# A change to a kernel

A Trainium2 kernel in raw Bass. Each change is traced through the code before it is run; then its result is given, and at the end why.

## The inputs

The reference program's inputs, by name, type and shape:

~~~text
x: float32 [2, 256, 256]
ctx_768: float32 [2, 4096, 192]
mask_BxS_bf1: bool [2, 256]
mask_BxS2_bf1: bool [2, 4096]
L0_xattn_Wq: float32 [256, 256]
L0_xattn_bq: float32 [256]
L0_xattn_Wk: float32 [192, 256]
L0_xattn_bk: float32 [256]
L0_xattn_Wv: float32 [192, 256]
L0_xattn_bv: float32 [256]
L0_xattn_Wo: float32 [256, 256]
L0_xattn_bo: float32 [256]
L0_attn_Uq: float32 [8, 32, 32]
L0_attn_Vq: float32 [8, 32, 32]
L0_attn_bq: float32 [8, 32]
L0_attn_Uk: float32 [8, 32, 32]
L0_attn_Vk: float32 [8, 32, 32]
L0_attn_bk: float32 [8, 32]
L0_attn_Uv: float32 [8, 32, 32]
L0_attn_Vv: float32 [8, 32, 32]
L0_attn_bv: float32 [8, 32]
L0_ffn_gate_w: float32 [16, 256]
L0_ffn_w1: float32 [16, 256, 128]
L0_ffn_w3: float32 [16, 256, 128]
L0_ffn_w2: float32 [16, 128, 256]
L1_xattn_Wq: float32 [256, 128]
L1_xattn_Wk: float32 [192, 128]
L1_xattn_Wv: float32 [192, 256]
L1_xattn_W_film_in: float32 [256, 512]
L1_xattn_b_film_in: float32 [512]
L1_xattn_W_film_out: float32 [256, 512]
L1_xattn_b_film_out: float32 [512]
L1_xattn_g_norm_in: float32 [256]
L1_xattn_b_norm_in: float32 [256]
L1_xattn_g_norm_out: float32 [256]
L1_xattn_b_norm_out: float32 [256]
L1_xattn_g_ffn: float32 [256]
L1_xattn_b_ffn: float32 [256]
L1_xattn_W1: float32 [256, 1024]
L1_xattn_b1: float32 [1024]
L1_xattn_W2: float32 [1024, 256]
L1_xattn_b2: float32 [256]
L1_xattn_log_dt: float32 [256]
L1_xattn_A_re: float32 [256, 64]
L1_xattn_A_im: float32 [256, 64]
L1_xattn_C_re: float32 [256, 64]
L1_xattn_C_im: float32 [256, 64]
L1_xattn_D_skip: float32 [256]
L1_xattn_mod_gate: float32 []
L1_attn_W_Q: float32 [8, 256, 32]
L1_attn_W_K: float32 [8, 256, 32]
L1_attn_W_V: float32 [8, 256, 32]
L1_attn_W_G: float32 [256, 256]
L1_attn_W_O: float32 [256, 256]
L1_attn_gn_weight: float32 [256]
L1_attn_gn_bias: float32 [256]
L1_ffn_W: float32 [32, 256, 256]
L1_ffn_b: float32 [32, 256]
L1_ffn_ids: int32 [8]
L1_ffn_weights: float32 [8]
~~~

## The kernel

This version passes the check below. Parts that the changes do not touch are left out, as marked.

~~~python
import math
import numpy as np
import concourse.bass as bass
from concourse import mybir
F32 = mybir.dt.float32
BF16 = mybir.dt.bfloat16
F32R = mybir.dt.float32r
I32 = mybir.dt.int32
U8 = mybir.dt.uint8
BYTES = {F32: 4, F32R: 4, BF16: 2, I32: 4, U8: 1}
ALU = mybir.AluOpType
ACT = mybir.ActivationFunctionType
AX = mybir.AxisListType
P = 128
D = 256
DC = 192
DCM = DC - P
NB = 2
S = 256
T = NB * S
NT = T // P
S2 = 4096
H0, D0 = 16, 16
BLK = 512
NBB = S2 // BLK
NBLK = NB * NBB
NH = NB * H0
NCH = S2 // P
VW = D0 + 1
NSTK = 3
STACK = ((0, 0, 0), (D0, 1, 0), (2 * D0 + 1, 0, 1))
# ... lines 32 to 37 left out
    def up(self, ins, by=1):
        self.n += by
        return ins.then_inc(self.sem, by)
    def at(self, n):
        return self.sem, self.base + n
class Steps:
    def __init__(self, eng, own):
        self.eng, self.own, self.last = eng, own, None
    def do(self, ins, flag=None):
        flag = flag or self.own
        flag.up(ins)
        self.last = flag
# ... lines 50 to 52 left out
    def then(self, ins, flag=None):
# ... lines 54 to 71 left out
def build(nc, ins, out):
    pe, act, dve, pool, sp = nc.tensor, nc.scalar, nc.vector, nc.gpsimd, nc.sync
    END = nc.sbuf_usable_end // 32 * 32
    marks, flags, idle = [], [], []
    spot = [-(-nc.sbuf_base // 32) * 32]
    def sb(name, shape, dt=F32):
        size = -(-math.prod(shape[1:]) * BYTES[dt] // 32) * 32
        spot[0] += size
        assert spot[0] <= END, (name, spot[0] - END)
        return nc.alloc_sbuf_tensor_at(name, shape, dt, offset=spot[0] - size)
    def phase_begins(at=None):
        marks.append(spot[0])
        spot[0] = spot[0] if at is None else at
# ... lines 85 to 87 left out
        spot[0] = marks.pop()
        idle.extend((f.sem, f.base + f.n) for f in flags.pop())
    def flag(name):
        f = Flag(*idle.pop(0)) if idle else Flag(nc.alloc_semaphore(name), 0)
        flags[-1].append(f)
        return f
# ... lines 94 to 97 left out
    def row(name):
        return ins[name].rearrange("(a n) -> a n", a=1)
    def halves(name):
        return ins[name].rearrange("(k p) n -> p k n", p=P)
    phase_begins()
    bank = nc.alloc_psum_tensor("bank", [P, 8, 512], F32)
    ident = sb("ident", [P, P])
# ... lines 105 to 108 left out
    xn = sb("xn", [P, NT, D])
    xT = sb("xT", [P, 2, T])
# ... lines 111 to 116 left out
    turned, xT_made = flag("turned"), flag("xT_made")
    proj_made, x_added = flag("proj_made"), flag("x_added")
    vec = Steps(dve, flag("vec"))
# ... lines 120 to 129 left out
        ident_made.up(pool.affine_select(out=ident[:, :], in_=ident[:, :], compare_op=ALU.not_equal, fill=1.0,
                                         base=0, pattern=[[-1, P]], channel_multiplier=1))
# ... lines 132 to 152 left out
    def turn_tensor(src, banks=(0, 1)):
        for kt in range(2):
            for i in range(NT):
                t = pe.transpose(bank[:, banks[kt], i * P:(i + 1) * P], src(i, kt), ident[:, :])
            turned.up(t)
    def turn_scalar(k, banks=(0, 1)):
        for kt in range(2):
            act.wait_ge(*turned.at(2 * k + kt + 1))
            xT_made.up(act.copy(xT[:, kt, :], bank[:, banks[kt], :]))
    def project_tensor(srcT, w, bias, first_bank):
        for i in range(NT):
            for kt in range(2):
                t = pe.matmul(bank[:, first_bank + i, 0:D], srcT[:, kt, i * P:(i + 1) * P], w[:, kt, :],
                              start=(kt == 0), stop=(kt == 1 and bias is None))
            if bias is not None:
                t = pe.matmul(bank[:, first_bank + i, 0:D], ones[0:1, 0:P], bias, start=False, stop=True)
            proj_made.up(t)
    def add_vector(k, first_bank):
        for i in range(NT):
            dve.wait_ge(*proj_made.at(NT * k + i + 1))
            vec.do(dve.tensor_tensor(x[:, i, :], bank[:, first_bank + i, 0:D], x[:, i, :], ALU.add), x_added)
    def tokens_of(a):
        return lambda i, kt: a[:, i, kt * P:(kt + 1) * P]
    NSTATE, LA, LB = 64, 32, 8
    W2S = 2 * NSTATE
    HALVINGS = 10
    LATER = END - 2 * S2 * 4 - 4 * 4 * DC * 4
    below = spot[0]
    spot[0] = LATER
    Bp = [sb(f"Bp{c}", [P, 4, LB, 32]) for c in "ri"]
    spot[0] = END - 2 * S2 * 4
    Ap = [sb(f"Ap{c}", [P, 4, LA, 32]) for c in "ri"]
    spot[0] = below
# ... lines 186 to 258 left out
    k_parts_d = nc.dram_tensor("k_parts_d", [NB * D, 2, S2], F32).ap()
# ... lines 260 to 269 left out
    def keys_sync():
# ... lines 271 to 278 left out
        for name, at, n in WEIGHTS:
# ... lines 280 to 283 left out
        for n in range(NBLK):
# ... lines 285 to 287 left out
            cols = slice(blk * BLK, (blk + 1) * BLK)
# ... lines 289 to 306 left out
    def keys_scalar():
# ... lines 308 to 328 left out
        for n in range(NBLK):
# ... lines 330 to 341 left out
            if n in (3, 4):
                act.wait_ge(*turned.at(n - 2))
# ... lines 344 to 406 left out
    def keys_tensor():
# ... lines 408 to 416 left out
        def turn_tokens(kt):
            if kt == 0:
                pe.wait_ge(*ln_made.at(4))
            else:
                pe.wait_ge(*xT_made.at(1))
# ... lines 422 to 424 left out
        def queries(mt):
            pe.wait_ge(*wq_in.at(32))
            pe.wait_ge(*xT_made.at(2))
            if mt:
                pe.wait_ge(*q_taken.at(1))
            for kt in range(2):
                t = pe.matmul(bank[:, 7, :], wq[:, kt, mt * P:(mt + 1) * P], xT[:, kt, :], start=(kt == 0), stop=(kt == 1))
# ... lines 432 to 437 left out
        for n in range(NBLK):
# ... lines 439 to 444 left out
            for m, at in ((0, 0), (1, P), (2, 2 * D)):
                if n:
                    pe.wait_ge(*kl_done.at(3 * (n - 1) + m + 1))
                for k, (w, c) in enumerate(products):
                    t = pe.matmul(bank[:, 2 + m, :], w[:, at:at + P], c[:, :], start=(k == 0), stop=(k == 4))
                k_made.up(t)
            for q in range(BLK // P):
# ... lines 452 to 454 left out
                for k, (w, c) in enumerate(products):
# ... lines 456 to 466 left out
    NP_, HALF_P = NH // 2, P // 2
# ... lines 468 to 470 left out
    ks = [sb(f"ks{j}", [P, S2], F32R) for j in range(2)]
    qs = [sb(f"qs{j}", [P, S], F32R) for j in range(3)]
# ... lines 473 to 486 stand in the diff
    key_in = [[flag(f"key_in{j}{q}") for q in range(4)] for j in range(2)]
    query_in = [flag(f"query_in{j}") for j in range(3)]
# ... lines 489 to 495 stand in the diff
        m, u = p + 1 + (j + LEAD) // 16, (j + LEAD) % 16
        return steps_of(m, u) if m < NP_ else [(NP_ - 1, "rows")] * (m == NP_ and u == 0)
    def beside(p, j):
        return ahead(p, j) + [(p - 1, "sums")] * (j == 4 and p > 0)
    passing = [what for u in range(16) for what in steps_of(0, u)]
    passing += [what for u in range(LEAD) for what in steps_of(1, u)]
    for p in range(NP_):
        for j in range(16):
            passing += beside(p, j)
    passing += [(NP_ - 1, "sums")]
    place = {what: at for at, what in enumerate(passing)}
    def powers_pool():
# ... lines 508 to 544 left out
        keep(Ap[0][:, :, 0, :], AR)
        keep(Ap[1][:, :, 0, :], AI)
        keep(Bp[0][:, :, 1, :], a[0][:, :])
        keep(Bp[1][:, :, 1, :], a[1][:, :])
        gps.then(pool.memset(Bp[0][:, :, 0, :], 1.0))
        gps.then(pool.memset(Bp[1][:, :, 0, :], 0.0))
        def square(cur):
            z, y = zz[cur], zz[1 - cur]
            cmul(y[0][:, :], y[1][:, :], z[0][:, :], z[1][:, :], z[0][:, :], z[1][:, :],
                 *(q[:, 0, 0:4, :].rearrange("p a g -> p (a g)") for q in (s1, s2)))
            return 1 - cur
        def extend(pw, m, cur):
            zb = [q[:, :].rearrange("p (q a g) -> p q a g", q=4, a=1).to_broadcast([P, 4, min(m, LA // 4), 32]) for q in zz[cur]]
            for lo in range(0, m, LA // 4):
                n = min(m, LA // 4)
                cmul(pw[0][:, :, m + lo:m + lo + n, :], pw[1][:, :, m + lo:m + lo + n, :],
                     pw[0][:, :, lo:lo + n, :], pw[1][:, :, lo:lo + n, :],
                     zb[0], zb[1], s1[:, :, 0:n, :], s2[:, :, 0:n, :])
        cur = 0
        for m in (2, 4):
            cur = square(cur)
            extend(Bp, m, cur)
        for m in (1, 2, 4, 8, 16):
# ... lines 568 to 573 stand in the diff
                sp.wait_ge(*st_made.at(UNITS * (p - 2)))
            for a in range(2):
                query_in[p % 3].up(sp.dma_start(qs[p % 3][HALF_P * a:HALF_P * a + NROW, :].bitcast(F32),
                                                q_stack_d[2 * p + a]), 16)
# ... lines 578 to 602 stand in the diff
            if u == 0:
                pe.wait_ge(*query_in[p % 3].at(32 * (p // 3 + 1)))
                if p < 2:
                    pe.wait_ge(*kones_in[p].at(32))
            if u % 4 == 0:
                pe.wait_ge(*key_in[p % 2][c // 2].at(96 * (p // 2 + 1)))
            if at >= 2:
                pe.wait_ge(*max_read.at(at - 1))
            for a in range(2):
                rows = slice(HALF_P * a, HALF_P * a + NROW)
                t = pe.matmul(bank[:, 2 * (at % 2) + a, :], qs[p % 3][rows, qt * P:(qt + 1) * P],
                              ks[p % 2][rows, c * 512:(c + 1) * 512], start=True, stop=True)
            max_made.up(t)
        def turn_rows(p):
            at = place[p, "rows"]
            pe.wait_ge(*nmax_made.at(p + 1))
            pe.wait_ge(*max_read.at(at - 1))
            for qt in range(2):
                t = pe.transpose(bank[:, 2 * (at % 2), qt * P:(qt + 1) * P], nmax[:, qt, :], ident[:, :])
            max_made.up(t)
        def add_quarters(p):
            at = place[p, "sums"]
            pe.wait_ge(*oT_copied.at(p + 1))
            pe.wait_ge(*max_read.at(at - 1))
            for a in range(2):
                for qt in range(2):
                    t = pe.matmul(bank[:, 2 * (at % 2), (2 * a + qt) * 32:(2 * a + qt) * 32 + VW],
                                  oT[:, a * S + qt * P:a * S + (qt + 1) * P], fold[:, :], start=True, stop=True)
            max_made.up(t)
        def scores(p, j):
            at = UNITS * p + 2 * j
            if j == 0:
                pe.wait_ge(*max_read.at(place[p, "rows"] + 1))
            if at >= 2:
                pe.wait_ge(*p_made.at(at - 1))
            for c in range(2):
                k0 = (2 * j + c) * P
                for a in range(2):
                    rows = slice(HALF_P * a, HALF_P * a + NROW)
                    t = pe.matmul(bank[:, 4 + (at + a) % 3, c * S:(c + 1) * S], ks[p % 2][rows, k0:k0 + P],
# ... lines 643 to 645 left out
        def weigh(p, g, a):
            at = UNITS * p + 4 * g
            b, h = p // (H0 // 2), 2 * p % H0 + a
# ... lines 649 to 651 left out
            for c in range(4):
                t = pe.matmul(bank[32 * c:32 * c + VW, 7, a * S:(a + 1) * S], V[:, b * NCH + 4 * g + c, h, :],
                              pT[:, (at + 2 * (c // 2) + a) % 8, c % 2 * S:(c % 2 + 1) * S],
                              start=(g == 0 and a == 0), stop=(g == G - 1 and a == 1))
            pv_made.up(t)
# ... lines 657 to 660 left out
                max_step(p, u)
        def weigh_half(step):
# ... lines 663 to 668 stand in the diff
            pass_on(*passing[at])
        for p in range(NP_):
            for j in range(16):
                scores(p, j)
                for what in ahead(p, j):
                    pass_on(*what)
# ... lines 675 to 690 stand in the diff
                                          ones[0:1, :].rearrange("p (a n) -> p a n", a=1).to_broadcast([1, 8, 512])), 16)
        def exps(p, u):
            at = UNITS * p + u
            act.wait_ge(*st_made.at(at + 1))
            if at >= 8:
                act.wait_ge(*pv_made.at(2 * (at // 4 - 2) + 1 + at % 2))
            p_made.up(act.activation(pT[:, at % 8, :], bank[:, 4 + at % 3, :], ACT.Exp))
        def sum_out(p):
            act.wait_ge(*pv_made.at(16 * (p + 1)))
            if p:
                act.wait_ge(*max_made.at(place[p - 1, "sums"] + 1))
            oT_copied.up(act.copy(oT[:, :], bank[:, 7, :]))
        for p in range(NP_):
            for u in range(UNITS):
                exps(p, u)
# ... lines 706 to 712 stand in the diff
            dve.wait_ge(*max_made.at(at + 1))
            b0 = 2 * (at % 2)
            max_read.up(dve.tensor_reduce(rmax[p % 2][:, :, qt, c], bank[:, b0:b0 + 2, :], AX.X, ALU.max))
            if u == 15:
                dve.wait_ge(*max_read.at(at + 1))
                nmax_made.up(dve.tensor_reduce(nmax[:, :, :].rearrange("p t (a m) -> p a t m", a=2)[:, :, :, MAX_ROW],
                                               rmax[p % 2][:, :, :, :], AX.X, ALU.max, negate=True))
        def copy_rows(p):
            at = place[p, "rows"]
            dve.wait_ge(*max_made.at(at + 1))
            for a in range(2):
# ... lines 724 to 741 stand in the diff
            fold_made.up(dve.tensor_copy(fold[32 * q:32 * q + 32, :], ident[0:32, 0:VW]))
        dve.wait_ge(*nmax_zeroed.at(1))
        for p, u in passing:
# ... lines 745 to 759 stand in the diff
    HA, DA = 8, 32
    NU = 2 * NT
# ... lines 762 to 781 left out
    sA = sb("sA", [P, HA, S])
# ... lines 783 to 791 left out
    def low_sync():
# ... lines 793 to 795 left out
        for k, c in enumerate("qk"):
            lowb_in.up(sp.dma_start(lowb[:, k, :], ins["L0_attn_b" + c].rearrange("(m h) d -> (h d) m", m=2)), 16)
        lowb_in.up(sp.dma_start(lowbv[:, 0, :], ins["L0_attn_bv"].rearrange("h d -> (h d)").rearrange("(a n) -> a n", a=1)
                                .to_broadcast([P, D])), 16)
# ... lines 800 to 802 left out
        for k, n in enumerate(("in", "out")):
            film_w_in.up(sp.dma_start(film[:, k, :, :], halves("L1_xattn_W_film_" + n)), 16)
# ... lines 805 to 811 left out
    def low_tensor():
# ... lines 813 to 824 left out
        for m in range(2):
            pe.wait_ge(*xT_made.at(5 + m))
# ... lines 827 to 898 left out
    def low_vector():
# ... lines 900 to 933 left out
        def divide(u):
            i, m = u // 2, u % 2
            dve.wait_ge(*oA_made.at(u + 1))
            o = bank[:, 4 + 2 * m, 0:256].rearrange("p (h d) -> p h d", h=4)
            vec.then(dve.reciprocal(rA[:, :], o[:, :, DA]))
            vec.then(dve.tensor_tensor(oA[:, :, :], o[:, :, 0:DA],
                                       rA[:, :].rearrange("p (h a) -> p h a", a=1).to_broadcast([P, 4, DA]), ALU.mult), oA_read)
            vec.then(dve.tensor_tensor(x[:, i, m * P:(m + 1) * P], x[:, i, m * P:(m + 1) * P],
                                       oA[:, :, :].rearrange("p h d -> p (h d)"), ALU.add))
# ... lines 943 to 968 left out
        flag(n) for n in ("gate_in", "gw_turned", "gwT_made", "lg_made", "nm_made", "prob_made", "gu_made", "gate_done",
                          "hid_done", "y_made", "y_added"))
# ... lines 971 to 984 left out
    def moe_tensor():
        pe.wait_ge(*film_w_in.at(64))
        for kt in range(2):
# ... lines 988 to 993 left out
        for kt in range(2):
# ... lines 995 to 997 left out
        pe.wait_ge(*xT_made.at(8))
# ... lines 999 to 1011 left out
        def up(e):
            j = e % 2
            pe.wait_ge(*w_in[e % 4].at(48 * (e // 4 + 1)))
            if e >= 2:
                pe.wait_ge(*hid_done.at(e - 1))
            for k in range(2):
                for kt in range(2):
                    t = pe.matmul(bank[:, 2 * j + k, :], w13[e % 4][:, k, kt, :], xT[:, kt, :], start=(kt == 0), stop=(kt == 1))
            gu_made.up(t)
# ... lines 1021 to 1107 left out
    H1, D1, KTOP = 4, 32, 32
    MASK_ROW = 3 * D1
    NROW1 = MASK_ROW + 1
    NTL, NGRP = NB * 2 * H1, NB * 2
    xkeep_d = nc.dram_tensor("xkeep_d", [2, P, NT, D], F32).ap()
    K_d = nc.dram_tensor("K_d", [S, D], F32).ap()
# ... lines 1114 to 1119 left out
    K1s = [sb(f"K1s{h}", [P, S2], F32R) for h in range(H1)]
    ahead_top = spot[0]
    spot[0] = ahead_top - H1 * S2 * 4
    tabs = sb("tabs", [P, 4, 2, S])
# ... lines 1124 to 1135 left out
    assert spot[0] <= ahead_top
    spot[0] = ahead_top
    qs1 = sb("qs1", [P, NB * H1, S], F32R)
    total = [sb("total0", [P, S2])]
    work = [sb(f"work{i}", [P, S2]) for i in range(3)]
    prepared = spot[0]
    spot[0] = prepared - S2 * 4
    xt_, xh_, norm_in = sb("xt_", [P, NT, D]), sb("xh_", [P, NT, D]), sb("norm_in", [P, 2, D])
    assert spot[0] <= prepared
    spot[0] = LATER + 2 * 4 * LB * 32 * 4
    wq1, wq3 = sb("wq1", [P, 2, P]), sb("wq3", [P, 2 * H1, 3, D1])
    assert spot[0] <= END - 2 * S2 * 4
    spot[0] = prepared
    k1_in = [[flag(f"k1_in{h}{k}") for k in range(4)] for h in range(H1)]
    wq1_in, norm_in_in, wq3_made, qone_made, q1_made, q1_high, q1_low, xh_made1, x_kept = (flag(n) for n in (
        "wq1_in", "norm_in_in", "wq3_made", "qone_made", "q1_made", "q1_high", "q1_low", "xh_made1", "x_kept"))
    def load_keys1(b, h, k):
        cols = slice(k * 1024, (k + 1) * 1024)
        r = slice(b * P + h * D1, b * P + (h + 1) * D1)
# ... lines 1155 to 1160 stand in the diff
            load_keys1(0, 0, k)
        for k, n in enumerate(("g_norm_in", "b_norm_in")):
            norm_in_in.up(sp.dma_start(norm_in[:, k, :], row("L1_xattn_" + n).to_broadcast([P, D])), 16)
        for h in range(1, H1):
# ... lines 1165 to 1167 left out
        for k, a in enumerate((xt_, xh_)):
            x_kept.up(sp.dma_start(xkeep_d[k], a[:, :, :]), 16)
    def prep_pool():
# ... lines 1171 to 1173 left out
        wq3_made.up(pool.tensor_scalar(wq3[:, :, :, :], wq1[:, :, :].rearrange("p k (h a d) -> p (k h) a d", h=H1, a=1)
                                       .to_broadcast([P, 2 * H1, 3, D1]), 1.0, 0.0, ALU.mult, ALU.add))
        pool.wait_ge(*norm_in_in.at(32))
        pool.wait_ge(*wq3_made.at(1))
        pool.wait_ge(*ln_made.at(4 * 5))
        xh_made1.up(pool.tensor_tensor(xh_[:, :, :], xh_[:, :, :], norm_in[:, 0:1, :].to_broadcast([P, NT, D]), ALU.mult))
# ... lines 1180 to 1185 stand in the diff
        pe.wait_ge(*xT_made.at(10))
        for h in range(H1):
            for kt in range(2):
                t = pe.matmul(bank[0:MASK_ROW, 4 + h, :], wq3[:, kt * H1 + h, :, :].rearrange("p a d -> p (a d)"), xT[:, kt, :],
                              start=(kt == 0), stop=(kt == 1))
            q1_made.up(t)
# ... lines 1192 to 1197 stand in the diff
            q1_high.up(act.activation(qs1[0:MASK_ROW, h:NB * H1:H1, :], bank[0:MASK_ROW, 4 + h, :].rearrange("p (b s) -> p b s", b=NB),
                                      ACT.Identity, scale=1.0 / math.sqrt(D1)))
    def prep_vector():
# ... lines 1201 to 1203 left out
        low = slice(2 * D1, MASK_ROW)
        for h in range(H1):
            dve.wait_ge(*q1_high.at(h + 1))
            q1_low.up(dve.scalar_tensor_tensor(qs1[low, h:NB * H1:H1, :], bank[low, 4 + h, :].rearrange("p (b s) -> p b s", b=NB),
                                               1.0 / math.sqrt(D1), qs1[low, h:NB * H1:H1, :], ALU.mult, ALU.subtract))
# ... lines 1209 to 1211 left out
    NQ = 8
# ... lines 1213 to 1229 left out
    assert spot[0] <= LATER, spot[0] - LATER
    spot[0] = LATER
    cn = [sb(f"cn{j}", [P, 4, DC]) for j in range(NCN)]
# ... lines 1233 to 1239 stand in the diff
    cn_in = [flag(f"cn_in{j}") for j in range(NCN)]
    s_made, s_taken, sel, over_made, over_summed, over_in, exact, picked = (flag(n) for n in (
        "s_made", "s_taken", "sel", "over_made", "over_summed", "over_in", "exact", "picked"))
    lsum_made, ebias_made, added, below_made, e_summed = (flag(n) for n in (
        "lsum_made", "ebias_made", "added", "below_made", "e_summed"))
# ... lines 1245 to 1251 stand in the diff
        return 3 * (t // H1) + t % H1
    LAST = NTL - 1
    LATE = NTL - 2
    def pieces_of(s, k):
        return ([("cut", s - 2, k)] * (2 <= s <= NTL) + [("new", s + 1, k)] * (s + 1 < NTL)
                + [("cut", LAST, k - 1)] * (s == NTL and k > 0))
    order = [("new", 0, k) for k in range(4)]
    for s in range(NTL + 1):
        for k in range(4):
# ... lines 1261 to 1270 stand in the diff
            sp.wait_ge(*K_copied.at(2 * t + 2))
            for q in range(4):
                at = t * P + q * 32
                K_stored.up(sp.dma_start(K_d.rearrange("(a b) d -> b a d", b=LB)[:, :, at:at + 32],
                                         kst[t][32 * q:32 * q + LB, :, :]), 16)
        def load_context(at):
            if at >= NCN:
                sp.wait_ge(*c0_made.at(at - NCN + 1))
            cn_in[at % NCN].up(sp.dma_start(cn[at % NCN][:, :, :],
                                            ctxn_d[at // (2 * NQ)][:, at % NQ * 4:at % NQ * 4 + 4, :]), 16)
        for at in range(NCN):
            load_context(at)
        def after_cut(t):
            sp.wait_ge(*s_made.at(nth["cut", t, 3] + 1))
        at = NCN
        for s in range(6, NTL + 1):
            if s < 6 + H1:
# ... lines 1288 to 1290 left out
            if s == NTL - 1:
                after_cut(LAST - 3)
                for k in range(4):
                    tabs_in.up(sp.dma_start(tabs[:, k, :, :], ins["dft"][k].rearrange("(t p) n -> p t n", p=P)), 16)
            if s == NTL:
                after_cut(LAST - 2)
                film_in.up(sp.dma_start(wvf1[:, :, :], wvf_d[0:P]), 16)
                film_in.up(sp.dma_start(wvf2[:, :, :], wvf_d[P:DC]), 16)
                for k, n in enumerate(("in", "out")):
# ... lines 1300 to 1308 stand in the diff
        ff_in.up(sp.dma_start(W1[:, :, :], halves("L1_xattn_W1")), 16)
        after_cut(LAST)
        film_in.up(sp.dma_start(mgate[:, :], ins["L1_xattn_mod_gate"].rearrange("(a n) -> a n", a=1).to_broadcast([P, 1])), 16)
        sp.wait_ge(*K_stored.at(16 * 8))
        KT_in.up(sp.dma_start(KT[:, :, :], K_d.rearrange("(t p) d -> p t d", p=P)), 16)
        while at < NQ * NGRP:
            load_context(at)
            at += 1
        vecs_in.up(sp.dma_start(xt[:, :, :], xkeep_d[0]), 16)
        for k, n in enumerate(("g_ffn", "b_ffn")):
            ff_in.up(sp.dma_start(gcol[:, k, :], ins["L1_xattn_" + n].rearrange("(k p) -> p k", p=P)), 16)
# ... lines 1320 to 1342 stand in the diff
            q = slice(qt * P, (qt + 1) * P)
            b0 = 2 * (at % 3)
            if what == "new":
                pe.wait_ge(*k1_in[h][k].at(64 * (b + 1)))
            else:
                pe.wait_ge(*below_made.at(4 * t + k + 1))
            if at >= 3:
                pe.wait_ge(*s_taken.at(at - 2))
            for c in range(2):
                keys = slice((2 * k + c) * 512, (2 * k + c + 1) * 512)
                m = pe.matmul(bank[:, b0 + c, :], qs1[0:NROW1, b * H1 + h, q], K1s[h][0:NROW1, keys],
                              start=True, stop=(what == "new"))
                if what == "cut":
                    m = pe.matmul(bank[:, b0 + c, :], minus[:, :], below[:, keys], start=False, stop=True)
            s_made.up(m)
        def sum_over(t):
# ... lines 1359 to 1365 stand in the diff
            if grp < NGRP - 1:
                pe.wait_ge(*added.at(4 * (3 * grp + 2) + n // 2 + 1))
            else:
# ... lines 1369 to 1375 stand in the diff
            total_turned.up(m)
        def weigh_quad(grp, n):
            at = NQ * grp + n
            pe.wait_ge(*aT_made.at(at + 1))
            pe.wait_ge(*cn_in[at % NCN].at(16 * (at // NCN + 1)))
            if n == 0 and grp:
                pe.wait_ge(*c0_copied.at(grp))
            for c in range(4):
                m = pe.matmul(bank[:, 7, grp % 2 * 256:grp % 2 * 256 + DC], aT[at % 2][:, c, :], cn[at % NCN][:, c, :],
                              start=(n == 0 and c == 0), stop=(n == NQ - 1 and c == 3))
            c0_made.up(m)
# ... lines 1387 to 1410 stand in the diff
            if n:
                weigh_quad(NGRP - 1, n - 1)
        weigh_quad(NGRP - 1, NQ - 1)
        for i in range(NT):
            pe.wait_ge(*c0_copied.at(i + 1))
            for k, (lo, n) in enumerate(((0, P), (P, DCM))):
                m = pe.transpose(bank[0:n, 4 + k, i * P:(i + 1) * P], c0[:, i, lo:lo + n], ident[:, :])
                if i == NT - 1:
                    c0_turned.up(m)
    def best_scalar():
        def copy_scores(t, k):
# ... lines 1422 to 1424 left out
            if t % H1 == 0 and t >= 3 * H1:
                act.wait_ge(*total_turned.at(NQ * (t // H1 - 2)))
            if t == 3:
                act.wait_ge(*x_kept.at(32))
            if t % H1 and nth_added(t) > 3:
                act.wait_ge(*added.at(4 * (nth_added(t) - 4) + k + 1))
# ... lines 1431 to 1437 stand in the diff
            act.wait_ge(*e_summed.at(t + 1))
            lsum_made.up(act.activation(lsum[:, j:j + 1], ssum[:, j:j + 1], ACT.Ln, scale=float(H1)))
        def exp_bias(t):
            j = t % 2
            act.wait_ge(*lsum_made.at(t + 1))
            ebias_made.up(act.activation(ebias[:, j:j + 1], lsum[:, j:j + 1], ACT.Identity, bias=ntop[:, j:j + 1], scale=-1.0))
        def mark_below(t, k, n):
            act.wait_ge(*picked.at(t + 1))
            if t:
                act.wait_ge(*s_made.at(nth["cut", t - 1, k + n - 1] + 1))
            part = slice(k * 1024, (k + n) * 1024)
            below_made.up(act.activation(below[:, part], home(t)[:, part], ACT.Relu, bias=steep_thr[:, t % 2:t % 2 + 1],
                                         scale=-STEEP), n)
# ... lines 1451 to 1458 left out
        def copy_quad(grp, n):
            at = NQ * grp + n
            act.wait_ge(*total_turned.at(at + 1))
            if at >= 2:
                act.wait_ge(*c0_made.at(at - 1))
# ... lines 1464 to 1473 stand in the diff
        for s in range(NTL + 1):
            for k in range(4):
                for what, t, piece in pieces_of(s, k):
                    if what == "new":
# ... lines 1478 to 1500 stand in the diff
        for k, n in enumerate((P, DCM)):
            act.wait_ge(*c0_turned.at(k + 1))
            c0T_made.up(act.copy(c0T[k][:, :], bank[0:n, 4 + k, :]))
    def best_vector():
# ... lines 1505 to 1526 left out
        def over_to_sbuf(t):
            dve.wait_ge(*over_summed.at(t + 1))
            over_in.up(dve.tensor_copy(over_i[t % 2][:, :], bank[0:1, 6, 0:1]))
        def settle(t):
            j = t % 2
            dve.wait_ge(*over_in.at(t + 1))
# ... lines 1533 to 1544 left out
            picked.up(dve.tensor_scalar(ntop[:, j:j + 1], top[j][:, 0:1], -1.0, None, ALU.mult))
        def add_late(t, k):
            part = slice(k * 1024, (k + 1) * 1024)
            dve.wait_ge(*s_taken.at(nth["cut", t, k] + 1))
            if t == LATE:
# ... lines 1550 to 1552 left out
            late_added.up(dve.tensor_tensor(total[(NGRP - 1) % 3][:, part], total[(NGRP - 1) % 3][:, part], home(t)[:, part], ALU.add))
        def copy_c0(grp):
            dve.wait_ge(*c0_made.at(NQ * (grp + 1)))
            if grp == 0:
                dve.wait_ge(*tmask_made.at(1))
                dve.wait_ge(*K_stored.at(16 * 8))
            c0_copied.up(dve.tensor_scalar(c0[:, grp, :], bank[:, 7, grp % 2 * 256:grp % 2 * 256 + DC], tmask[:, grp:grp + 1],
                                           None, ALU.mult))
        minus_made.up(dve.tensor_scalar(minus[:, :], identb[:, :], -1.0, None, ALU.mult))
        for s in range(NTL + 1):
# ... lines 1563 to 1571 stand in the diff
            if s == 1:
                dve.wait_ge(*tm_in.at(16))
# ... lines 1574 to 1583 stand in the diff
                continue
            acc = total[t // H1 % 3]
            for k in range(4):
                part = slice(k * 1024, (k + 1) * 1024)
# ... lines 1588 to 1593 left out
    HR, DR = 8, 32
# ... lines 1595 to 1598 left out
    rtab = sb("rtab", [P, 4, 2, S])
# ... lines 1600 to 1610 left out
    def ret_load_sync():
        ids_in.up(sp.dma_start(ids[:, :], row("L1_ffn_ids")), 16)
        ids_in.up(sp.dma_start(wts[:, :], row("L1_ffn_weights").to_broadcast([P, KA])), 16)
# ... lines 1614 to 1618 left out
        for k in range(KA):
# ... lines 1620 to 1622 left out
            wsel_in.up(sp.dma_start(bsel[:, k, :], ins["L1_ffn_b"][bass.ds(a, 1), :].to_broadcast([P, D])), 16)
        for c in "GO":
            ret_in.up(sp.dma_start(wr_[c][:, :, :], halves("L1_attn_W_" + c)), 16)
# ... lines 1626 to 1670 left out
    def film_tensor():
# ... lines 1672 to 1711 left out
        turn_tensor(tokens_of(xh), banks=(2, 3))
        pe.wait_ge(*W1g_made.at(2))
        pe.wait_ge(*ff2_in.at(16))
        pe.wait_ge(*xT_made.at(12))
        def up(m):
            if m >= 2:
                pe.wait_ge(*ffh_made.at(m - 1))
            for kt in range(2):
                t = pe.matmul(bank[:, 2 + m % 2, :], W1g[:, kt, m * P:(m + 1) * P], xT[:, kt, :], start=(kt == 0), stop=(kt == 1))
            ff_up.up(t)
# ... lines 1722 to 1735 left out
        turn_scalar(5, banks=(2, 3))
# ... lines 1737 to 1741 left out
    def film_vector():
# ... lines 1743 to 1757 left out
        for kt in range(2):
# ... lines 1759 to 1796 left out
        dve.wait_ge(*xT_made.at(12))
# ... lines 1798 to 1836 left out
    def ret_tensor():
        for kt in range(2):
# ... lines 1839 to 1843 left out
        pe.wait_ge(*xT_made.at(14))
# ... lines 1845 to 1870 left out
        def weigh(n):
# ... lines 1872 to 1875 left out
            for lo, kt, c in ((0, 0, slice(0, 2)), (P, 1, slice(2, 3))):
                for h in range(4):
                    cols = slice((4 * m + h) * DR, (4 * m + h + 1) * DR)
# ... lines 1879 to 1887 left out
        def turn_batch(src, b, to_bank, done):
            for kt in range(2):
                for t_ in range(2):
                    t = pe.transpose(bank[:, to_bank, (2 * kt + t_) * P:(2 * kt + t_ + 1) * P], src(2 * b + t_, kt), ident[:, :])
            done.up(t)
        def project_batch(w, b, done):
            for i in (2 * b, 2 * b + 1):
                for kt in range(2):
                    t = pe.matmul(bank[:, 4 + i, 0:D], xT[:, kt, i * P:(i + 1) * P], w[:, kt, :], start=(kt == 0), stop=(kt == 1))
                done.up(t)
# ... lines 1898 to 1918 left out
        for kt in range(2):
# ... lines 1920 to 2040 left out
~~~

## The check

Each version is built for the chip and then run in the instruction-level simulator with its race detector on. The run must end, and the outputs must be finite and agree with the reference within bounds. A version can fail by a data race, a semaphore race, a deadlock, NaN or inf, wrong values, a read of memory that it has not written, or a refusal by the build. The simulator fills memory that was never written with NaN and refuses most reads of bytes that still belong to an earlier tile.

## Change 1, to the kernel above

~~~diff
--- before.py
+++ after.py
@@ -473,14 +473,14 @@
     pT = sb("pT", [P, 8, 2 * S])
     rmax = [sb(f"rmax{j}", [P, 2, 2, 8]) for j in range(2)]
     nmax = sb("nmax", [P, 2, P])
-    ao = sb("ao", [P, NP_, 2, 2, D0])
+    sums = sb("sums", [P, NP_, 4, VW])
+    wo, bob = sb("wo", [P, 2, D]), sb("bob", [P, 1, D])
     oT = sb("oT", [P, 2 * S])
     fold = sb("fold", [P, VW])
-    rden = sb("rden", [P, 2, 2])
+    rden = sb("rden", [P, NP_, 4])
     s1, s2 = (sb(n, [P, 4, LA // 4, 32]) for n in ("s1", "s2"))
-    wo = pT[:, 2, :].rearrange("p (k n) -> p k n", k=2)
-    bo = pT[0:1, 3, 0:D]
-    aoc = pT[:, 0:2, :].rearrange("p a (t d) -> p (a t) d", t=2)
+    aoc = s1[:, :, :, :].rearrange("p i a g -> p i (a g)")
+    assert spot[0] <= LATER, spot[0]
     powers_made, fold_made, pv_zeroed, nmax_zeroed = (flag(n) for n in (
         "powers_made", "fold_made", "pv_zeroed", "nmax_zeroed"))
     kones_in = [flag(f"kones_in{j}") for j in range(2)]
@@ -489,7 +489,7 @@
     max_made, max_read, nmax_made = (flag(n) for n in ("max_made", "max_read", "nmax_made"))
     st_made, p_made, pv_made, oT_copied, den_made, o_done = (flag(n) for n in (
         "st_made", "p_made", "pv_made", "oT_copied", "den_made", "o_done"))
-    wo_in, aoc_made = flag("wo_in"), flag("aoc_made")
+    wo_in, aoc_made, x_biased = flag("wo_in"), flag("aoc_made"), flag("x_biased")
     def steps_of(m, u):
         return [(m, u)] + [(m - 1, "rows")] * (u == 0 and m > 0)
     def ahead(p, j):
@@ -568,6 +568,15 @@
             cur = square(cur)
             extend(Ap, m, cur)
         powers_made.up(pool.tensor_scalar(Bp[1][:, :, :, :], Bp[1][:, :, :, :], -1.0, 0.0, ALU.mult, ALU.add))
+        pool.wait_ge(*powers_made.at(1))
+        pool.wait_ge(*wo_in.at(32))
+        x_biased.up(pool.tensor_tensor(x[:, :, :], x[:, :, :], bob[:, :, :].to_broadcast([P, NT, D]), ALU.add))
+    def load_key_parts(queue, p, a, q):
+        cols = slice(q * 1024, (q + 1) * 1024)
+        n = 2 * p + a
+        for r0, kp, qp in STACK:
+            key_in[p % 2][q].up(queue.dma_start(ks[p % 2][HALF_P * a + r0:HALF_P * a + r0 + D0, cols].bitcast(F32),
+                                                k_parts_d[n * D0:(n + 1) * D0, kp, cols]), 16)
     def heads_sync():
         def load_queries(p):
             if p >= 3:
@@ -578,25 +587,21 @@
         def load_keys(p, q):
             if p >= 2:
                 sp.wait_ge(*st_made.at(UNITS * (p - 2) + 8 * (q + 1)))
-            cols = slice(q * 1024, (q + 1) * 1024)
             for a in range(2):
-                n = 2 * p + a
-                for r0, kp, qp in STACK:
-                    key_in[p % 2][q].up(sp.dma_start(ks[p % 2][HALF_P * a + r0:HALF_P * a + r0 + D0, cols].bitcast(F32),
-                                                     k_parts_d[n * D0:(n + 1) * D0, kp, cols]), 16)
+                load_key_parts(sp, p, a, q)
         load_queries(0)
-        for q in range(4):
+        load_key_parts(sp, 0, 0, 0)
+        for q in range(1, 4):
             load_keys(0, q)
         load_queries(1)
         for q in range(4):
             load_keys(1, q)
+        wo_in.up(sp.dma_start(wo[:, :, :], halves("L0_xattn_Wo")), 16)
+        wo_in.up(sp.dma_start(bob[:, 0, :], row("L0_xattn_bo").to_broadcast([P, D])), 16)
         for p in range(2, NP_):
             load_queries(p)
             for q in range(4):
                 load_keys(p, q)
-        sp.wait_ge(*pv_made.at(16 * NP_))
-        wo_in.up(sp.dma_start(wo, halves("L0_xattn_Wo")), 16)
-        wo_in.up(sp.dma_start(bo, row("L0_xattn_bo")), 16)
     def heads_tensor():
         def max_step(p, u):
             at, c, qt = place[p, u], u // 2, u % 2
@@ -663,6 +668,22 @@
             last = step // 2 - 1
             if last >= 0:
                 weigh(last // G, last % G, step % 2)
+        def turn_batch(b):
+            pe.wait_ge(*aoc_made.at(2 * b + 2))
+            for kt in range(2):
+                for qt in range(2):
+                    t = pe.transpose(bank[:, 1, (2 * kt + qt) * P:(2 * kt + qt + 1) * P], aoc[:, 2 * b + qt, kt * P:(kt + 1) * P], ident[:, :])
+            turned.up(t)
+        def project_batch(b):
+            pe.wait_ge(*wo_in.at(32))
+            pe.wait_ge(*xT_made.at(2 + b + 1))
+            if b:
+                pe.wait_ge(*x_added.at(2))
+            for i in (2 * b, 2 * b + 1):
+                for kt in range(2):
+                    t = pe.matmul(bank[:, 3, i % 2 * D:(i % 2 + 1) * D], xT[:, kt, i * P:(i + 1) * P], wo[:, kt, :],
+                                  start=(kt == 0), stop=(kt == 1))
+                proj_made.up(t)
         pe.wait_ge(*fold_made.at(4))
         pe.wait_ge(*pv_zeroed.at(1))
         for at in range(place[1, LEAD - 1] + 1):
@@ -675,16 +696,19 @@
                 if j == 4 and p:
                     add_quarters(p - 1)
                 weigh_half(16 * p + j)
+                if p == NP_ - 1 and j == 6:
+                    turn_batch(0)
+                if p == NP_ - 1 and j == 9:
+                    project_batch(0)
         for step in range(16 * NP_, 16 * NP_ + 2):
             weigh_half(step)
         add_quarters(NP_ - 1)
-        pe.wait_ge(*aoc_made.at(NT))
-        turn_tensor(tokens_of(aoc))
-        pe.wait_ge(*xT_made.at(4))
-        pe.wait_ge(*wo_in.at(32))
-        project_tensor(xT, wo, bo, 2)
+        turn_batch(1)
+        project_batch(1)
     def heads_scalar():
         for j in range(2):
+            if j:
+                load_key_parts(act, 0, 1, 0)
             for a in range(2):
                 r = HALF_P * a + MAX_ROW
                 kones_in[j].up(act.dma_start(ks[j][r:r + 1, :].rearrange("p (a n) -> p a n", a=8).bitcast(F32),
@@ -706,7 +730,8 @@
                 if u == 3 and p:
                     sum_out(p - 1)
         sum_out(NP_ - 1)
-        turn_scalar(1)
+        act.wait_ge(*turned.at(4))
+        xT_made.up(act.copy(xT[:, :, S:2 * S], bank[:, 1, :].rearrange("p (k n) -> p k n", k=2)))
     def heads_vector():
         def max_step(p, u):
             at, c, qt = place[p, u], u // 2, u % 2
@@ -724,18 +749,30 @@
                 r = HALF_P * a + MAX_ROW
                 t = dve.tensor_copy(qs[p % 3][r:r + 1, :], bank[r:r + 1, 2 * (at % 2), 0:S])
             max_read.up(t)
-        def divide(p):
+        def take_sums(p):
             at = place[p, "sums"]
-            o = bank[:, 2 * (at % 2), 0:P].rearrange("p (a t k) -> p a t k", a=2, t=2)
             dve.wait_ge(*max_made.at(at + 1))
-            if p:
-                dve.wait_ge(*max_read.at(place[p - 1, "sums"] + 1))
-            den_made.up(dve.reciprocal(rden[:, :, :], o[:, :, :, D0]))
-            dve.wait_ge(*den_made.at(p + 1))
-            for a in range(2):
-                for qt in range(2):
-                    t = dve.tensor_scalar(ao[:, p, a, qt, :], o[:, a, qt, 0:D0], rden[:, a, qt:qt + 1], None, ALU.mult)
-            max_read.up(t)
+            max_read.up(dve.tensor_copy(sums[:, p, :, :], bank[:, 2 * (at % 2), 0:P].rearrange("p (n k) -> p n k", n=4)[:, :, 0:VW]))
+        def divide(b):
+            pairs = slice(b * H0 // 2, (b + 1) * H0 // 2)
+            dve.wait_ge(*max_read.at(place[pairs.stop - 1, "sums"] + 1))
+            if b == 0:
+                dve.wait_ge(*powers_made.at(1))
+            den_made.up(dve.reciprocal(rden[:, pairs, :], sums[:, pairs, :, D0]))
+            dve.wait_ge(*den_made.at(b + 1))
+            for qt in range(2):
+                aoc_made.up(dve.tensor_tensor(
+                    aoc[:, 2 * b + qt, :].rearrange("p (h a d) -> p h a d", h=H0 // 2, a=2),
+                    sums[:, pairs, qt:4:2, 0:D0],
+                    rden[:, pairs, qt:4:2].rearrange("p h (a d) -> p h a d", d=1).to_broadcast([P, H0 // 2, 2, D0]), ALU.mult))
+        def add_batch(b):
+            if b == 0:
+                dve.wait_ge(*turned.at(3))
+                xT_made.up(dve.tensor_copy(xT[:, :, 0:S], bank[:, 1, :].rearrange("p (k n) -> p k n", k=2)))
+                dve.wait_ge(*x_biased.at(1))
+            dve.wait_ge(*proj_made.at(2 * b + 2))
+            for i in (2 * b, 2 * b + 1):
+                vec.do(dve.tensor_tensor(x[:, i, :], bank[:, 3, i % 2 * D:(i % 2 + 1) * D], x[:, i, :], ALU.add), x_added)
         nmax_zeroed.up(dve.memset(nmax[:, :, :], 0.0))
         pv_zeroed.up(dve.memset(bank[:, 7, :], 0.0))
         for q in range(4):
@@ -745,15 +782,15 @@
             if u == "rows":
                 copy_rows(p)
             elif u == "sums":
-                divide(p)
+                if p == NP_ - 2:
+                    divide(0)
+                take_sums(p)
+                if p == NP_ - 2:
+                    add_batch(0)
             else:
                 max_step(p, u)
-        dve.wait_ge(*max_read.at(len(passing)))
-        for i in range(NT):
-            b, qt = i // 2, i % 2
-            aoc_made.up(dve.tensor_copy(aoc[:, i, :].rearrange("p (h a d) -> p h a d", h=H0 // 2, a=2),
-                                        ao[:, b * H0 // 2:(b + 1) * H0 // 2, :, qt, :]))
-        add_vector(0, 2)
+        divide(1)
+        add_batch(1)
     run(heads_sync, powers_pool, heads_vector, heads_scalar, heads_tensor)
     phase_ends()
     phase_ends()
@@ -1155,6 +1192,21 @@
         for s, part in enumerate((0, 1, 0)):
             k1_in[h][k].up(sp.dma_start(K1s[h][s * D1:(s + 1) * D1, cols].bitcast(F32), k1_parts_d[r, part, cols]), 16)
         k1_in[h][k].up(sp.dma_start(K1s[h][MASK_ROW:NROW1, cols].bitcast(F32), mask_d[b:b + 1, cols]), 16)
+    kst = [a.rearrange("p i d -> p (i d)").rearrange("p (a g) -> p a g", a=LA) for a in (xn[:, :, :], xT[:, :, :])]
+    K_made, K_copied, K_stored = flag("K_made"), flag("K_copied"), flag("K_stored")
+    def kernel_sixteenth(at, k_bank):
+        for i in range(4 * at, 4 * at + 4):
+            hs, g = slice(i // 32 * NSTATE, (i // 32 + 1) * NSTATE), i % 32
+            for c in range(2):
+                for q in range(4):
+                    m = pe.matmul(bank[32 * q:32 * q + LB, k_bank, i % 16 * LA:(i % 16 + 1) * LA],
+                                  Bp[c][hs, q, :, g], Ap[c][hs, q, :, g], start=(c == 0), stop=(c == 1))
+        if at % 4 == 3:
+            K_made.up(m)
+    def copy_kernel(n, k_bank):
+        act.wait_ge(*K_made.at(n + 1))
+        K_copied.up(act.copy(kst[n // 2][:, :, n % 2 * 16:n % 2 * 16 + 16].rearrange("p a g -> p g a"),
+                             bank[:, k_bank, :].rearrange("p (g a) -> p g a", a=LA)))
     def prep_sync():
         wq1_in.up(sp.dma_start(wq1[:, :, :], halves("L1_xattn_Wq")), 16)
         for k in range(4):
@@ -1180,6 +1232,9 @@
         pool.wait_ge(*xh_made1.at(1))
         xh_made1.up(pool.tensor_tensor(xh_[:, :, :], xh_[:, :, :], norm_in[:, 1:2, :].to_broadcast([P, NT, D]), ALU.add))
     def prep_tensor():
+        pe.wait_ge(*powers_made.at(1))
+        for at in range(4):
+            kernel_sixteenth(at, 2)
         pe.wait_ge(*ln_made.at(4 * 4))
         turn_tensor(tokens_of(xt_))
         pe.wait_ge(*wq3_made.at(1))
@@ -1192,6 +1247,7 @@
     def prep_scalar():
         norm_scalar(3)
         turn_scalar(4)
+        copy_kernel(0, 2)
         norm_scalar(4)
         for h in range(H1):
             act.wait_ge(*q1_made.at(h + 1))
@@ -1233,7 +1289,6 @@
     total += [sb(f"total{i}", [P, S2]) for i in (1, 2)]
     aT = [xT[:, j, :].rearrange("p (c q) -> p c q", c=4) for j in range(2)]
     c0 = xn[:, :, 0:DC]
-    kst = [a.rearrange("p i d -> p (i d)").rearrange("p (a g) -> p a g", a=LA) for a in (xn[:, :, :], xT[:, :, :])]
     ctxn_d = ins["ctx_768"].rearrange("b (c p) d -> b p c d", p=P)
     flagged = dve.alloc_register("flagged")
     minus_made = flag("minus_made")
@@ -1245,7 +1300,6 @@
     late_added = flag("late_added")
     total_turned, aT_made, c0_made, c0_copied, tm_in, tmask_made, c0_turned, c0T_made = (flag(n) for n in (
         "total_turned", "aT_made", "c0_made", "c0_copied", "tm_in", "tmask_made", "c0_turned", "c0T_made"))
-    K_made, K_copied, K_stored = flag("K_made"), flag("K_copied"), flag("K_stored")
     def home(t):
         return total[t // H1 % 3] if t % H1 == 0 else work[(3 * (t // H1) + t % H1 - 1) % 3]
     def nth_added(t):
@@ -1261,10 +1315,15 @@
             order += pieces_of(s, k)
     order += [("cut", LAST, 3)]
     nth = {what: at for at, what in enumerate(order)}
-    def quads(s):
-        grp, k = (s - 6) // H1, (s - 6) % H1
-        return [(grp, n) for n in ((0, 1), (2, 3, 4), (5, 6, 7), ())[k]] if s >= 6 and grp < NGRP - 1 else []
-    K_SHARE = (2, 1, 1)
+    quads = {}
+    for grp in range(NGRP - 1):
+        first = 4 * grp + 6
+        spots = [(first + j // 2, j % 2 * 2) for j in range(NQ)]
+        if grp == NGRP - 2:
+            spots = [(first, 0), (first, 2)] + [(first + 1, k) for k in range(4)] + [(first + 2, k) for k in range(2)]
+        for n, (s, k) in enumerate(spots):
+            quads[4 * s + k] = (grp, n)
+    K_FROM, K_BANK = 4, 7
     def best_sync():
         tm_in.up(sp.dma_start(tm8[:, :], ins["mask_BxS_bf1"].rearrange("b (t p) -> p (b t)", p=P)), 16)
         for t in range(2):
@@ -1300,9 +1359,10 @@
                     film_in.up(sp.dma_start(gb[:, k, :], row("L1_xattn_b_film_" + n).to_broadcast([P, 2 * D])), 16)
                 for k, n in enumerate(NAMES):
                     vecs_in.up(sp.dma_start(vecs[:, k, :], row("L1_xattn_" + n).to_broadcast([P, D])), 16)
-            for _ in quads(s):
-                load_context(at)
-                at += 1
+            for k in range(4):
+                if 4 * s + k in quads:
+                    load_context(at)
+                    at += 1
         after_cut(LAST - 1)
         sp.wait_ge(*x_kept.at(32))
         film_in.up(sp.dma_start(xh[:, :, :], xkeep_d[1]), 16)
@@ -1320,23 +1380,6 @@
         ff_in.up(sp.dma_start(b1[:, :], ins["L1_xattn_b1"].rearrange("(k p) -> p k", p=P)), 16)
         ff2_in.up(sp.dma_start(W2[:, :, :], halves("L1_xattn_W2")), 16)
     def best_tensor():
-        made = [0]
-        def kernel_share(n):
-            for at in range(4 * made[0], 4 * (made[0] + n)):
-                if at % 16 == 0:
-                    if at:
-                        pe.wait_ge(*K_copied.at(at // 16))
-                    else:
-                        pe.wait_ge(*powers_made.at(1))
-                        pe.wait_ge(*q1_low.at(H1))
-                hs, g = slice(at // 32 * NSTATE, (at // 32 + 1) * NSTATE), at % 32
-                for c in range(2):
-                    for q in range(4):
-                        m = pe.matmul(bank[32 * q:32 * q + LB, 7, at % 16 * LA:(at % 16 + 1) * LA],
-                                      Bp[c][hs, q, :, g], Ap[c][hs, q, :, g], start=(c == 0), stop=(c == 1))
-                if at % 16 == 15:
-                    K_made.up(m)
-            made[0] += n
         def piece(what, t, k):
             b, qt, h = t // 8, t // H1 % 2, t % H1
             at = nth[what, t, k]
@@ -1359,7 +1402,7 @@
             pe.wait_ge(*over_made.at(t + 1))
             if t:
                 pe.wait_ge(*over_in.at(t))
-            pe.wait_ge(*aT_made.at(sum(len(quads(s)) for s in range(t + 1))))
+            pe.wait_ge(*aT_made.at(total_turned.n))
             over_summed.up(pe.matmul(bank[0:1, 6, 0:1], over[:, :], ones[:, 0:1], start=True, stop=True))
         def turn_quad(grp, n):
             at = NQ * grp + n
@@ -1369,7 +1412,7 @@
                 pe.wait_ge(*late_added.at(4 + n // 2 + 1))
             if at:
                 pe.wait_ge(*aT_made.at(at))
-            pe.wait_ge(*over_in.at(min(NTL, 4 * grp + 6 + (n >= 2) + (n >= 5))))
+            pe.wait_ge(*over_in.at(over_summed.n))
             for c in range(4):
                 k0 = (4 * n + c) * P
                 m = pe.transpose(bank[:, 6, c * P:(c + 1) * P], total[grp % 3][:, k0:k0 + P], ident[:, :])
@@ -1387,24 +1430,28 @@
         pe.wait_ge(*qone_made.at(1))
         pe.wait_ge(*q1_low.at(1))
         for k in range(4):
+            if k == 1:
+                pe.wait_ge(*K_copied.at(1))
             if k == 2:
                 pe.wait_ge(*q1_low.at(H1))
             piece("new", 0, k)
         pe.wait_ge(*minus_made.at(1))
-        for s in range(NTL + 1):
-            for k in range(4):
-                for what in pieces_of(s, k):
-                    piece(*what)
-                if k == 0 and 1 <= s <= NTL:
-                    sum_over(s - 1)
-                if s < len(K_SHARE):
-                    kernel_share(K_SHARE[s])
-                if 1 <= k <= len(quads(s)):
-                    turn_quad(*quads(s)[k - 1])
-                if 2 <= k <= len(quads(s)) + 1:
-                    weigh_quad(*quads(s)[k - 2])
-            if len(quads(s)) == 3:
-                weigh_quad(*quads(s)[2])
+        for g in range(4 * (NTL + 1)):
+            s, k = g // 4, g % 4
+            for what in pieces_of(s, k):
+                piece(*what)
+            if s and k == (s < NTL):
+                sum_over(s - 1)
+            if g < 12:
+                if g % 4 == 0:
+                    pe.wait_ge(*K_copied.at(g // 4 + 1))
+                kernel_sixteenth(K_FROM + g, K_BANK)
+            if g - 1 in quads:
+                weigh_quad(*quads[g - 1])
+            if g in quads and g - 1 in quads:
+                turn_quad(*quads[g])
+            if g + 1 in quads and g not in quads:
+                turn_quad(*quads[g + 1])
         piece("cut", LAST, 3)
         for n in range(NQ):
             turn_quad(NGRP - 1, n)
@@ -1431,7 +1478,6 @@
             s_taken.up(act.copy(home(t)[:, k * 1024:(k + 1) * 1024], bank[:, b0:b0 + 2, :].rearrange("p c n -> p (c n)")))
         def sum_best(t):
             j = t % 2
-            act.wait_ge(*picked.at(t + 1))
             e_summed.up(act.activation(etop[:, :], top[j][:, :], ACT.Exp, bias=ntop[:, j:j + 1], accum_out=ssum[:, j:j + 1]))
         def log_sum(t):
             j = t % 2
@@ -1464,10 +1510,6 @@
             else:
                 act.wait_ge(*K_stored.at(16 * 8))
             aT_made.up(act.copy(xT[:, at % 2, :], bank[:, 6, :]))
-        def copy_kernel(n):
-            act.wait_ge(*K_made.at(n + 1))
-            K_copied.up(act.copy(kst[n // 2][:, :, n % 2 * 16:n % 2 * 16 + 16].rearrange("p a g -> p g a"),
-                                 bank[:, 7, :].rearrange("p (g a) -> p g a", a=LA)))
         act.preload_act_table_set("natural_log_exp_and_others")
         for k in range(4):
             copy_scores(0, k)
@@ -1478,23 +1520,25 @@
                         copy_scores(t, piece)
                     else:
                         exps(t, piece)
-                if 1 <= s <= NTL:
+                if 1 <= s < NTL:
+                    if k % 2:
+                        mark_below(s - 1, k - 1, 2)
+                    if k == 1:
+                        sum_best(s - 1)
+                    if k == 2:
+                        log_sum(s - 1)
+                    if k == 3:
+                        exp_bias(s - 1)
+                if s == NTL:
+                    mark_below(s - 1, k, 1)
                     if k == 0:
                         sum_best(s - 1)
-                    if s == NTL:
-                        mark_below(s - 1, k, 1)
-                    elif k % 2:
-                        mark_below(s - 1, k - 1, 2)
-                    if k == 0:
                         log_sum(s - 1)
-                    if k == (s < NTL):
                         exp_bias(s - 1)
-                if s < len(K_SHARE):
-                    share = sum(4 * n for n in K_SHARE[:s]) + K_SHARE[s] * (k + 1)
-                    if share % 4 == 0:
-                        copy_kernel(share // 4 - 1)
-                if 1 <= k <= len(quads(s)):
-                    copy_quad(*quads(s)[k - 1])
+                if s < 3 and k == 3:
+                    copy_kernel(s + 1, K_BANK)
+                if 4 * s + k in quads:
+                    copy_quad(*quads[4 * s + k])
         exps(LAST, 3)
         for n in range(NQ):
             copy_quad(NGRP - 1, n)
@@ -1563,9 +1607,8 @@
             for k in range(4):
                 if s < NTL:
                     candidates(s, k)
-                if k == 0 and 1 <= s <= NTL:
+                if k == (s < NTL) and 1 <= s <= NTL:
                     over_to_sbuf(s - 1)
-                if k == (s < NTL) and 1 <= s <= NTL:
                     settle(s - 1)
             if s < NTL:
                 rounds(s)
@@ -1574,10 +1617,12 @@
                 tmask_made.up(dve.tensor_copy(tmask[:, :], tm8[:, :]))
             if s >= 9 and (s - 9) % H1 == 0:
                 copy_c0((s - 9) // H1)
-        for t, grp in ((LATE, NGRP - 2), (LAST, NGRP - 1)):
+        for t in (LATE, LAST):
             for k in range(4):
                 add_late(t, k)
-            copy_c0(grp)
+                if (t, k) == (LAST, 0):
+                    copy_c0(NGRP - 2)
+        copy_c0(NGRP - 1)
     def best_pool():
         for t in range(LATE):
             if t % H1 == 0:
~~~

### Trace

1. Hunks in order.
- Heads buffers: `ao` becomes `sums` [P,16,4,17]. `wo` and `bob` get their own space, `rden` grows, `aoc` becomes a view of `s1`, and an assert is added.
- Flag `x_biased` is added. Pool adds `bob` into `x`.
- `load_key_parts` is shared by sp and act for `key_in[0][0]`. `wo` is loaded early.
- PE gets `turn_batch` (bank 1) and `project_batch` (bank 3).
- Scalar copies the second half of `xT`. Vector gets `take_sums`, `divide(b)` and `add_batch`.
- `kst` and the `K_*` flags move before prep. The first quarter of the kernel uses bank 2 in prep, the rest bank 7 in best.
- `quads` becomes a dict over g=4s+k. `sum_over`, `over_to_sbuf`, `sum_best`, `log_sum`, `exp_bias` and `copy_c0(NGRP-2)` move.

2. Does `key_in[0][0]` still reach 96? sp issues a=0 (three DMAs) and act a=1 (three), each +16, so 96. PE waits for `96 * (0 + 1)`, which needs all six in full. The rows are 0-15, 16-31 and 33-48 of each half, and the ones row is 32, so they are disjoint. The next round needs `st_made` first.

3. Which max banks are live when `turn_batch(0)` writes bank 1 at p=15, j=6? `passing` has 256+16+16=288 entries. (15,"sums") is at 287, giving bank 2. (14,"sums") is at 286, giving bank 0. `ahead(15, j)` is empty for a positive LEAD. `scores(15,0)` already waits on `max_read.at(place[15,"rows"]+1)`, which covers every max step. Banks 1 and 3 are idle, scores use 4-6 and pv uses 7.

4. Heads counts. `turned` was 2 and becomes 3, then 4. `xT_made` is 3 from Vector and 4 from Scalar. `project_batch(b)` waits for `2 + b + 1`, which is 3 or 4. `proj_made` is 2, then 4, and `add_batch` waits `2*b+2`. Later layers wait for `xT_made` 5 and up, so the base holds. Can the two incrementers of `xT_made` cross? Scalar acts after `turned` 4, which follows `aoc_made` 4, issued by Vector after its own copy, and PE had waited for 3. They are ordered. Bank 3 reuse waits `x_added.at(2)`, and bank 1 reuse follows that same wait for 3.

5. Does Vector block the pipeline? At (14,"sums") it runs `divide(0)` over pairs 0-7, then `take_sums(14)` (PE j=4), then waits for `turned` 3 (j=6) and `proj_made` 2 (j=9). PE's scores and weigh wait on act only in between, and the last sums wait `max_read.at(286)`, already met. No cycle.

6. Layout: n = 2a+qt in `add_quarters`. `qt:4:2` picks a=0,1, and the output "(h a d)" takes [P,8,2,16]. `take_sums` reads only the 17 columns written of each 32. `s1` is the powers scratch; `divide(0)` waits `powers_made.at(1)`, raised on Pool after the last `extend`. The bias reaches `x` once, through Pool after `wo_in.at(32)`, and Vector waits `x_biased.at(1)`. Operands are SBUF only, legal for GpSimd.

7. Space: growth is about 3.6 KB (256+3072+240). The total cannot be formed, since lines are left out.

8. Kernel coverage: `kernel_sixteenth(at)` does i=4at..4at+3. Prep does at 0-3 and best does 4-15 for g 0-11. `K_made` rises at 3, 7, 11 and 15, and the waits `K_copied` at g=0, 4, 8 are 1, 2, 3. Act copies n=1, 2, 3 at s=0, 1, 2, k=3. Bank 7's earlier query data was covered by `q1_low.at(H1)` at k==2. Bank 2 is next written by piece 1 (b0=2), behind `K_copied.at(1)`. Rows 8-31 of each quadrant in bank 2 are read although unwritten by this kernel; the heads max steps wrote the whole bank, and only rows 0-7 are stored.

9. Is anything in prep using `xn` (kst[0]) or bank 2 from before? The printed norms make `xt_` and `xh_`. The norm bodies, `run` and the phase ending are left out, so an ordering with the MoE phase cannot be read. Nothing printed conflicts.

10. Quads: group 0 is at g=24,26,..,38, group 1 at 40..54, group 2 at 56,58,60,61,62,63,64,65. PE turns (0,0) at g=23 needing `added` 9, which is t=3, k=0, whose cut is at (5,0). g=25: weigh 0, turn 1. g=55: weigh (1,7), turn (2,0). g=59: turn (2,2). g=60: neither. g=61: weigh (2,2), turn (2,3). This continues to 65 with turn (2,7), and 66 weighs (2,7). Each quad is turned and weighed once.

11. Bank 6: `sum_over(14)` at g=61 waits aT_made 19, whose act copy is at (15,0). `sum_over(15)` at g=64 waits 22, copied at (15,3), which needs c0_made 20 from g=62. Both come earlier. `turn_quad` waits `over_in.at(over_summed.n)`, a PE-side count: 6 at g=25 and 16 at g=64, met by Vector at k=(s<NTL), which matches PE.

12. Act at (s,1) runs `mark_below`, waiting on `picked`, hence on PE's sum at (s,1). From act, that PE step needs only earlier work, such as `s_taken` of pieces from (s,0) or earlier, `below_made` of earlier tiles and copies before it. `sum_best` lost its `picked` wait, but `mark_below(s-1, 0, 2)` or `(s-1, 0, 1)` precedes it and waits for the same value. `exp_bias` at k=3 still precedes `exps` of the next s. Does a later `settle(t+2)` overwrite `ntop` early? It needs PE's sum at t+3, past the cut of t+1, hence `below_made(t+1)`, issued by act after `exp_bias(t)`.

13. `copy_c0(0)` at s=9 needs c0_made 8 (g=39) and `copy_c0(1)` at s=13 needs 16 (g=55). Weigh (1,0) at g=41 and (2,0) at g=57 wait for them. At the end, `late_added` 5 frees turns (3,0) and (3,1), then `copy_c0(2)` frees weigh (3,0). Bank 7 is not shared in time.

14. Contexts: 24 loads in the loop as before. Load j waits c0_made j+1. At s=6 that is 1 and 2, both by g=27, so key loads for t=9, needed at g=32, are not blocked in a ring. `cn` overlays `Bp`, but sp has waited `K_copied.at(4)`.

15. Weighing: no printed line fails. The riskiest new access is prep's early write of bank 2 and of `xn`. On the reuse side bank 2 is closed by `pe.wait_ge(*K_copied.at(1))` and `xn` by `dve.wait_ge(*K_stored.at(16 * 8))`, while the phase boundary is unseen. Next comes the early bank 1 and 3 use in heads, closed by the `place[p, "rows"] + 1` wait. The forecast is a pass, with residual risk of a race at the prep boundary.

Verdict before the run: it passes the check (chance of passing: 74 in 100).

### Result

The version passed the check. It also gave the right result on a Trainium2 chip.

## Why change 1 passed

A near version failed with a data race:

~~~text
PsumBankConflict: PSUM bank conflict (core 0): DVE READ(bank) and the earlier PE WRITE(bank) both use PSUM bank 3, partitions 0-31, and nothing orders them: the earlier instruction is PE instruction #3310 and engine DVE is only synchronized with PE instructions through #3308.
Prior Instruction I-8406 :  PE Matmult out=[dt.float32@bank_set+1792:[[4096, 128], [1, 256]]] in=[dt.float32@wo_1709_set+256:[[512, 128], [1, 256]], dt.float32@xT_55_set+640:[[1024, 128], [1, 128]]] start_tensor_calc=False stop_tensor_calc=True tile_size=(128, 128) tile_position=(0, 0)  update:S[proj_made]++1
[cut]
~~~

From that version to this one:

~~~diff
--- before.py
+++ after.py
@@ -771,6 +771,6 @@
                 xT_made.up(dve.tensor_copy(xT[:, :, 0:S], bank[:, 1, :].rearrange("p (k n) -> p k n", k=2)))
                 dve.wait_ge(*x_biased.at(1))
+            dve.wait_ge(*proj_made.at(2 * b + 2))
             for i in (2 * b, 2 * b + 1):
-                dve.wait_ge(*proj_made.at(i + 1))
                 vec.do(dve.tensor_tensor(x[:, i, :], bank[:, 3, i % 2 * D:(i % 2 + 1) * D], x[:, i, :], ALU.add), x_added)
         nmax_zeroed.up(dve.memset(nmax[:, :, :], 0.0))
~~~

The easiest place to break is `project_batch(b)`: both token tiles of a batch land in one PSUM bank, at `bank[:, 3, i % 2 * D:(i % 2 + 1) * D]`. Tile i fills one half and tile i+1 the other, so separate columns still share a bank.

`add_batch` holds Vector with `dve.wait_ge(*proj_made.at(2 * b + 2))` before the loop. Each tile raises `proj_made` once, so both tiles are written before Vector reads either half.

The near version waited for `proj_made.at(i + 1)` inside the loop. Its message names a PE write at offset 1792 = 3*512 + 256, with `xT` offset 640 = 512 + 128. That is b=0, i=1, kt=1, instruction #3310. Vector was synchronized only through #3308, likely tile 0's last matmul, so the read is likely tile 0's half. The message gives the rule: two engines in one bank and the same partitions, unordered. The PSUM skill page agrees that disjoint columns of a bank still collide.

The other direction is closed by `pe.wait_ge(*x_added.at(2))` before batch 1 writes bank 3. Earlier max steps are closed by the `place[p, "rows"] + 1` wait in `scores`. The near version was not shown run on a chip.

The trace in hindsight. The forecast was right. Step 4 decides it: it quotes the `2*b+2` wait and the `x_added.at(2)` wait, but treats the first as a count and never asks whether Vector may read one half of bank 3 while PE writes the other. Step 15 ranks prep's bank 2 and `xn` first and cites only the rows wait for bank 3.

Step 7 is false in "256+3072+240": `rden` grows from 16 bytes, padded to 32, to 256, so 224, and the sum is 3552.

Step 9 rested on left-out lines, and step 7 formed no total. The pass settles that the build found space and that the detector saw no race at the prep boundary in the simulator. The chip run gave right values, which shows that run only.

To carry over. When two tiles that had a PSUM bank each are packed into halves of one bank, check that the reading engine waits for the last write to that bank, not just for its own half, and that the next writer waits for the last read.
